# Double-buffered block rows with per-parity load semaphores, an earlier block load, and a respaced turn/convert/multiply schedule in both layers

A Trainium2 kernel in raw Bass, reviewed for correctness before it was run.

## The reference

~~~python
import numpy as np
import jax
import jax.numpy as jnp
def _softmax(x, axis=-1):
    return jax.nn.softmax(x, axis=axis)
def _gelu(x):
    return jax.nn.gelu(x, approximate=True)
def _silu(x):
    return jax.nn.silu(x)
def _sigmoid(x):
    return jax.nn.sigmoid(x)
def _layernorm(x, axis=-1, eps=1e-05):
    m = jnp.mean(x, axis=axis, keepdims=True)
    v = jnp.var(x, axis=axis, keepdims=True)
    return (x - m) / jnp.sqrt(v + eps)
def _scatter_add(tgt, idx, src, axis=0):
    return tgt.at[idx].add(src)
def _segment_sum(src, seg, n):
    return jax.ops.segment_sum(src, seg, n)
kernel_name = 'mk_rec_standalone_d1_rec_r8_ecd686'
def setup_inputs(seed: int=0):
    np.random.seed(seed)
    _w = jnp.asarray
    def _rec_inputs():
        import jax
        import jax.numpy as jnp
        _rk = jax.random.key(seed)
        r_x = jax.random.randint(jax.random.fold_in(_rk, 1), (2500,), 0, 2500, jnp.int32)
        return r_x
    r_x = _rec_inputs()
    def _L0_rec_setup():
        import jax, jax.numpy as jnp
        import numpy as np
        N_NODES = 2500
        N_EDGES = 40000
        D_EMB = 1024
        N_HID = 1024
        N_CLASS = 40
        def _spmm(row, col, val, x):
            msg = val[:, None] * x[col]
            return jax.ops.segment_sum(msg, row, num_segments=N_NODES)
        def _ngcf_layer(row, col, val, x, W1, W2):
            support = _spmm(row, col, val, x)
            return support @ W1 + support * x @ W2
        key = jax.random.key(seed)
        ks = jax.random.split(key, 10)
        x = jnp.arange(N_NODES, dtype=jnp.int64)
        edge_row = jax.random.randint(ks[0], (N_EDGES,), 0, N_NODES, dtype=jnp.int32)
        edge_col = jax.random.randint(ks[1], (N_EDGES,), 0, N_NODES, dtype=jnp.int32)
        edge_val = jax.random.uniform(ks[2], (N_EDGES,), dtype=jnp.float32)
        emb = jax.random.normal(ks[3], (N_NODES, D_EMB), dtype=jnp.float32) * 0.02
        s1 = 1.0 / np.sqrt(D_EMB)
        s2 = 1.0 / np.sqrt(N_HID)
        W1a = jax.random.normal(ks[4], (D_EMB, N_HID), dtype=jnp.float32) * s1
        W2a = jax.random.normal(ks[5], (D_EMB, N_HID), dtype=jnp.float32) * s1
        W1h = jax.random.normal(ks[6], (D_EMB, N_HID), dtype=jnp.float32) * s1
        W2h = jax.random.normal(ks[7], (D_EMB, N_HID), dtype=jnp.float32) * s1
        W1o = jax.random.normal(ks[8], (N_HID, N_CLASS), dtype=jnp.float32) * s2
        W2o = jax.random.normal(ks[9], (N_HID, N_CLASS), dtype=jnp.float32) * s2
        return {'x': x, 'edge_row': edge_row, 'edge_col': edge_col, 'edge_val': edge_val, 'emb': emb, 'W1a': W1a, 'W2a': W2a, 'W1h': W1h, 'W2h': W2h, 'W1o': W1o, 'W2o': W2o}
    _L0_rec_all = _L0_rec_setup()
    _L0_rec_in = {k: v for k, v in _L0_rec_all.items() if k in ('edge_row', 'edge_col', 'edge_val', 'emb', 'W1a', 'W2a', 'W1h', 'W2h', 'W1o', 'W2o')}
    del _L0_rec_all
    return {'r_x': r_x, 'L0_rec_edge_row': _L0_rec_in['edge_row'], 'L0_rec_edge_col': _L0_rec_in['edge_col'], 'L0_rec_edge_val': _L0_rec_in['edge_val'], 'L0_rec_emb': _L0_rec_in['emb'], 'L0_rec_W1a': _L0_rec_in['W1a'], 'L0_rec_W2a': _L0_rec_in['W2a'], 'L0_rec_W1h': _L0_rec_in['W1h'], 'L0_rec_W2h': _L0_rec_in['W2h'], 'L0_rec_W1o': _L0_rec_in['W1o'], 'L0_rec_W2o': _L0_rec_in['W2o']}
def reference(r_x, L0_rec_edge_row, L0_rec_edge_col, L0_rec_edge_val, L0_rec_emb, L0_rec_W1a, L0_rec_W2a, L0_rec_W1h, L0_rec_W2h, L0_rec_W1o, L0_rec_W2o):
    import jax
    import jax.numpy as jnp
    def _L0_rec_ref(x, edge_row, edge_col, edge_val, emb, W1a, W2a, W1h, W2h, W1o, W2o):
        import jax, jax.numpy as jnp
        import numpy as np
        N_NODES = 2500
        N_EDGES = 40000
        D_EMB = 1024
        N_HID = 1024
        N_CLASS = 40
        def _spmm(row, col, val, x):
            msg = val[:, None] * x[col]
            return jax.ops.segment_sum(msg, row, num_segments=N_NODES)
        def _ngcf_layer(row, col, val, x, W1, W2):
            support = _spmm(row, col, val, x)
            return support @ W1 + support * x @ W2
        h1 = jax.nn.relu(_ngcf_layer(edge_row, edge_col, edge_val, emb, W1a, W2a))
        h2 = jax.nn.relu(_ngcf_layer(edge_row, edge_col, edge_val, emb, W1h, W2h))
        out = _ngcf_layer(edge_row, edge_col, edge_val, h2, W1o, W2o)
        return jax.nn.log_softmax(out, axis=1)
    y = _L0_rec_ref(r_x, L0_rec_edge_row, L0_rec_edge_col, L0_rec_edge_val, L0_rec_emb, L0_rec_W1a, L0_rec_W2a, L0_rec_W1h, L0_rec_W2h, L0_rec_W1o, L0_rec_W2o)
    return y
_drawn_inputs = setup_inputs
def setup_inputs(seed=0):
    import zlib
    import numpy as np
    out = dict(_drawn_inputs(seed))
    spreads = {}
    factors = {'L0_rec_edge_val': 4.305,
     'L0_rec_emb': 3.361,
     'L0_rec_W1h': 3.345,
     'L0_rec_W2h': 8.0,
     'L0_rec_W2o': 8.0}
    for name, (base, spread) in spreads.items():
        noise = np.random.default_rng([zlib.crc32(name.encode()), seed]).standard_normal(out[name].shape)
        drawn = base * np.exp(spread * noise) if base else spread * noise
        out[name] = jnp.asarray(drawn.astype(out[name].dtype))
    for name, factor in factors.items():
        out[name] = (out[name] * factor).astype(out[name].dtype)
    return out
~~~

## The kernel before

This version passed the check below.

~~~python
from contextlib import ExitStack
import concourse.bass as bass
from concourse import mybir
DT = mybir.dt
F32, F32R, I32, BF16, F16 = DT.float32, DT.float32r, DT.int32, DT.bfloat16, DT.float16
ALU = mybir.AluOpType
ACT = mybir.ActivationFunctionType
AXIS = mybir.AxisListType
P = 128
N_NODES, N_EDGES, D, N_CLASS = 2500, 40000, 1024, 40
M = 125
BINS = N_NODES // M
EP = 125
EJ = N_EDGES // EP
TILE = 128
PAIR = 2 * TILE
PAIRS = (N_EDGES + BINS * (PAIR - 1)) // PAIR
RAW = 8
W_RAW = 4
MSG = (4, 8)
ROUND = RAW // 2
PAIRS = -(-PAIRS // ROUND) * ROUND
TILES = 2 * PAIRS
KC = D // P
HALF = 512
N_FIELDS = 5
GROUP = 8
COL_MID = N_NODES // 2
UNITS = (KC, KC // 2)
TURN = ({0: [0, 1], 1: [2], 2: [3], 3: [4], 4: [5], 5: [6], 6: [7]}, {0: [0, 1], 3: [2], 4: [3]})
CONVERT = ({0: [0, 1], 2: [2], 3: [3], 4: [4], 5: [5], 6: [6], 7: [7]}, {2: [0], 3: [1], 6: [2], 7: [3]})
MULTIPLY = ({1: [0], 2: [1], 3: [2], 4: [3], 5: [4], 6: [5], 7: [6]}, {4: [0], 5: [1], 7: [2]})
STARTS, EXTRAS = 0, 32
MAX_PAIR = PAIRS - 1
def ngcf_kernel(nc, edge_row, edge_col, edge_val, emb, w1h, w2h, w1o, w2o, out):
    h2 = nc.dram_tensor("h2", (N_NODES, D), F32, kind="Internal").ap()
    sources = [emb, h2]
    source_blocks = [t.rearrange("(b p) d -> b p d", p=M) for t in sources]
    h2_blocks = source_blocks[1]
    with ExitStack() as ctx:
        def sb(name, shape, dt):
            return ctx.enter_context(nc.sbuf_tensor(name, shape, dt))
        def sem(name):
            return ctx.enter_context(nc.semaphore(name))
        slot_val = sb("slot_val", [P, TILES], F32)
        slot_row = sb("slot_row", [P, TILES], F32)
        slot_col = sb("slot_col", [P, TILES + RAW], I32)
        gather_idx = sb("gather_idx", [P, RAW], I32)
        iota_row = sb("iota_row", [P, P], F32)
        row_hot = sb("row_hot", [P, 2, P], F32R)
        ident = sb("ident", [P, P], F32)
        table = sb("table", [P, 64], I32)
        stat = sb("stat", [P, 2, BINS], F32)
        def layer_sb(memory, layer):
            def named(name, shape, dt):
                return memory.enter_context(nc.sbuf_tensor(f"{name}{layer}", shape, dt))
            with nc.sbuf_tensor(f"raw{layer}", [P, RAW, D], F32) as raw:
                pass
            return (raw, named("msg_lo", [P, RAW, D], F32R),
                    named("msg_hi", [P, MSG[layer], D], F32R),
                    named("support", [P, D], F32),
                    named("block", [P, D], F32))
        hidden = ExitStack()
        w_hi = hidden.enter_context(nc.sbuf_tensor("w_hi", [P, 2 * KC, D], F32R))
        w_lo = hidden.enter_context(nc.sbuf_tensor("w_lo", [P, 2 * KC, D], F32R))
        with ExitStack() as binning:
            def bin_sb(name, shape, dt):
                return binning.enter_context(nc.sbuf_tensor(name, shape, dt))
            w_raw = bin_sb("w_raw", [P, W_RAW, D], F32)
            edge = bin_sb("edge", [P, 8, EJ], F32)
            edge_16 = bin_sb("edge_16", [P, N_FIELDS + 1, EJ], F16)
            hot_hi = bin_sb("hot_hi", [P, 2, GROUP, TILES], F16)
            hot_place = bin_sb("hot_place", [P, P, GROUP], F16)
            hot_lo = bin_sb("hot_lo", [P, 2, N_FIELDS, P, GROUP], F16)
            iota_place = bin_sb("iota_place", [P, P, GROUP], F16)
            iota_hi = bin_sb("iota_hi", [P, TILES], F16)
            lower = bin_sb("lower", [P, P], F32)
            ones = bin_sb("ones", [P, P], F32)
            bin_stat = bin_sb("bin_stat", [P, 6, BINS], F32)
            bin_int = bin_sb("bin_int", [P, BINS], I32)
        e_row_i, e_col_i = edge[0:EP, 0].bitcast(I32), edge[0:EP, 1].bitcast(I32)
        e_pos_i, e_tmp_i = e_row_i, e_col_i
        e_val, e_rowf, e_bin, e_ind, e_scan, e_tmp = (edge[0:EP, n] for n in range(2, 8))
        e_rank, e_hi = e_rowf, e_ind
        fields_bf, fields_f16 = edge_16[0:EP, 0:3].bitcast(BF16), edge_16[0:EP, 3:5]
        e_rloc, e_colc, e_lo = (edge_16[0:EP, n] for n in range(3, 6))
        with hidden:
            memory_0 = layer_sb(hidden, 0)
            h_sb = hidden.enter_context(nc.sbuf_tensor("h_sb", [P, D], F32))
            conv_hi = hidden.enter_context(nc.sbuf_tensor("conv_hi", [P, 2, 2, P], F32R))
            conv_lo = hidden.enter_context(nc.sbuf_tensor("conv_lo", [P, 2, 2, P], F32R))
        memory_1 = layer_sb(ctx, 1)
        conv_f32 = sb("conv_f32", [P, 2, 4, P], F32)
        w_out = sb("w_out", [P, 2, KC, N_CLASS], F32)
        logits_sb = sb("logits", [P, BINS, N_CLASS], F32)
        exps_sb = sb("exps", [P, BINS, N_CLASS], F32)
        raws, msgs_lo, msgs_hi, supports, blocks = zip(memory_0, memory_1)
        h_out, logits, exps = h_sb[0:M], logits_sb[0:M], exps_sb[0:M]
        ps = ctx.enter_context(nc.psum_tensor("ps", [P, 8, HALF], F32))
        BASE_BANK, FIELD_BANK = 0, 1
        SUM_BANK, OUT_BANK, T_BANK = (0, 2), 4, 6
        edges_in, consts_ready, counts_ready, base_ready = (
            sem("edges_in"), sem("consts_ready"), sem("counts_ready"), sem("base_ready"))
        place_ready, hot_ready, hot_used, slots_ready = (
            sem("place_ready"), sem("hot_ready"), sem("hot_used"), sem("slots_ready"))
        w_in = [sem(f"w_in{s}") for s in range(W_RAW)]
        w_hi_ready, w_lo_ready, w_out_in = sem("w_hi_ready"), sem("w_lo_ready"), sem("w_out_in")
        dve_step = sem("dve_step")
        LAYERS = (0, 1)
        def both(name):
            return [sem(f"{name}{layer}") for layer in LAYERS]
        row_in = [[sem(f"row_in{layer}_{s}") for s in range(RAW)] for layer in LAYERS]
        idx_copied, gathered = both("idx_copied"), both("gathered")
        gathers_begun, copies_begun = both("gathers_begun"), both("copies_begun")
        msg_hi_ready, msg_lo_ready, row_hot_ready = both("msg_hi_ready"), both("msg_lo_ready"), both("row_hot_ready")
        slot_free = both("slot_free")
        block_in, support_ready, product_ready = both("block_in"), both("support_ready"), both("product_ready")
        turned, conv_hi_ready, conv_lo_ready = both("turned"), both("conv_hi_ready"), sem("conv_lo_ready")
        unit_done, out_ready = both("unit_done"), both("out_ready")
        h2_stored = sem("h2_stored")
        soft_step, exp_ready, ln_ready, result_ready, stored = (
            sem("soft_step"), sem("exp_ready"), sem("ln_ready"), sem("result_ready"), sem("stored"))
        def bin_bounds(eng, b):
            first = eng.value_load(table[0:1, bass.ds(STARTS + b, 1)], min_val=0, max_val=MAX_PAIR)
            extra = eng.value_load(table[0:1, bass.ds(EXTRAS + b, 1)], min_val=0, max_val=MAX_PAIR)
            return first, extra
        def total_pairs(eng):
            return eng.value_load(table[0:1, STARTS + BINS:STARTS + BINS + 1], min_val=2 * ROUND, max_val=PAIRS)
        def portion(eng, first, extra, c, pair):
            lo = eng.snap(first + 1 + ((extra * c + KC - 1) >> 3))
            hi = eng.snap(first + 1 + ((extra * (c + 1) + KC - 1) >> 3))
            with eng.If(lo < hi):
                with eng.Fori(lo, hi) as i:
                    pair(i.with_bounds(min_val=1, max_val=MAX_PAIR))
        def unit_chunks(layer, u):
            size = KC // UNITS[layer]
            return range(u * size, (u + 1) * size)
        def turned_unit(layer, u):
            n = 2 * KC // UNITS[layer]
            return ps[:, T_BANK + u % 2, 0:n * P].rearrange("p (s m) -> p s m", s=n)[:, :, 0:M]
        block_ctx = ctx.enter_context(nc.Block())
        @block_ctx.sync
        def _(sp):
            sp.dma_start(e_row_i, edge_row.rearrange("(p j) -> p j", p=EP)).then_inc(edges_in, 16)
            sp.dma_start(e_col_i, edge_col.rearrange("(p j) -> p j", p=EP)).then_inc(edges_in, 16)
            sp.dma_start(e_val, edge_val.rearrange("(p j) -> p j", p=EP)).then_inc(edges_in, 16)
            for q in range(2 * KC):
                if q >= W_RAW:
                    sp.wait_ge(w_lo_ready, q - W_RAW + 1)
                w = (w1h, w2h)[q // KC]
                c = q % KC
                sp.dma_start(w_raw[:, q % W_RAW, :], w[c * P:(c + 1) * P, :]).then_inc(w_in[q % W_RAW], 16)
            sp.wait_ge(slots_ready, 1)
            total = total_pairs(sp)
            for layer in LAYERS:
                if layer == 1:
                    sp.wait_ge(h2_stored, 16 * BINS)
                    for k, w in enumerate((w1o, w2o)):
                        sp.dma_start(w_out[:, k], w.rearrange("(c p) k -> p c k", p=P)).then_inc(w_out_in, 16)
                with sp.Fori(0, total, RAW // 2) as i:
                    for s in range(RAW):
                        sp.wait_ge(row_in[layer][s], i * (32 // RAW) + 16)
                        sp.sem_inc(gathered[layer], 1)
            sp.wait_ge(result_ready, 1)
            sp.dma_start(out.rearrange("(b p) k -> p b k", p=M), logits).then_inc(stored, 16)
            sp.wait_ge(stored, 16)
        @block_ctx.gpsimd
        def _(pool):
            nc.gpsimd.iota(iota_row[:], pattern=[[1, P]], base=0, channel_multiplier=0,
                           allow_small_or_imprecise_dtypes=True).then_inc(consts_ready, 1)
            nc.gpsimd.iota(iota_place[:], pattern=[[1, P], [0, GROUP]], base=0, channel_multiplier=0,
                           allow_small_or_imprecise_dtypes=True).then_inc(consts_ready, 1)
            nc.gpsimd.iota(iota_hi[:], pattern=[[1, TILES]], base=0, channel_multiplier=0,
                           allow_small_or_imprecise_dtypes=True).then_inc(consts_ready, 1)
            nc.gpsimd.memset(ones[:], 1.0).then_inc(consts_ready, 1)
            pool.wait_ge(consts_ready, 4)
            nc.gpsimd.affine_select(out=lower[:], in_=ones[:], compare_op=ALU.is_gt, fill=0.0, base=0,
                                    pattern=[[1, P]], channel_multiplier=-1).then_inc(consts_ready, 1)
            nc.gpsimd.affine_select(out=ident[:], in_=ones[:], compare_op=ALU.is_equal, fill=0.0, base=0,
                                    pattern=[[1, P]], channel_multiplier=-1).then_inc(consts_ready, 1)
            for q in range(2 * KC):
                pool.wait_ge(w_hi_ready, q + 1)
                nc.gpsimd.tensor_tensor(w_lo[:, q, :], w_raw[:, q % W_RAW, :], w_hi[:, q, :].bitcast(F32),
                                        ALU.subtract).then_inc(w_lo_ready, 1)
            pool.wait_ge(w_lo_ready, 2 * KC)
            pool.wait_ge(slots_ready, 1)
            total = total_pairs(pool)
            for layer in LAYERS:
                if layer == 1:
                    pool.wait_ge(idx_copied[0], total + 1)
                    pool.sem_inc(copies_begun[layer], 1)
                    pool.wait_ge(h2_stored, 16 * BINS)
                source = sources[layer]
                ahead = RAW // 2
                def copy_idx(i, h):
                    nc.gpsimd.tensor_copy(gather_idx[:, 2 * h:2 * h + 2],
                                          slot_col[:, bass.ds(i * 2, 2)]).then_inc(idx_copied[layer], 1)
                def gather_pair(i, h):
                    pool.wait_ge(idx_copied[layer], i + 1)
                    for s in range(2):
                        if not isinstance(i, int):
                            pool.wait_ge(slot_free[layer], i * 2 + s + 1 + MSG[layer] - RAW)
                        pool.sem_inc(gathers_begun[layer], 1)
                        nc.gpsimd.indirect_dma_start(
                            out=raws[layer][:, 2 * h + s, :], out_offset=None, in_=source,
                            in_offset=bass.IndirectOffsetOnAxis(ap=gather_idx[:, 2 * h + s:2 * h + s + 1], axis=0),
                        ).then_inc(row_in[layer][2 * h + s], 16)
                    if not isinstance(i, int) or i >= ahead - 1:
                        pool.wait_ge(gathered[layer], (i + 1 - ahead) * 2 + 2)
                        pool.sem_inc(copies_begun[layer], 1)
                        copy_idx(i + 1, (h + 1) % ahead)
                for h in range(ahead):
                    copy_idx(h, h)
                for h in range(ahead):
                    gather_pair(h, h)
                with pool.Fori(ahead, total, ahead) as i:
                    i = i.with_bounds(min_val=ahead, max_val=PAIRS - ahead)
                    for h in range(ahead):
                        gather_pair(i + h, h)
        @block_ctx.scalar
        def _(act):
            nc.scalar.preload_act_table_set("natural_log_exp_and_others")
            for q in range(2 * KC):
                act.wait_ge(w_in[q % W_RAW], 16 * (q // W_RAW + 1))
                nc.scalar.activation(w_hi[:, q, :], w_raw[:, q % W_RAW, :], ACT.Copy).then_inc(w_hi_ready, 1)
            act.wait_ge(slots_ready, 1)
            for layer in LAYERS:
                raw, msg_hi, support, block = raws[layer], msgs_hi[layer], supports[layer][0:M], blocks[layer][0:M]
                def load_block(w):
                    act.dma_start(block, source_blocks[layer][bass.ds(w, 1)].rearrange("o p d -> (o p) d")
                                  ).then_inc(block_in[layer], 16)
                def pair(i):
                    slot = act.snap((i & (MSG[layer] // 2 - 1)) * 2)
                    raw_slot = act.snap((i & (RAW // 2 - 1)) * 2)
                    for s in range(2):
                        act.wait_ge(gathered[layer], i * 2 + s + 1)
                        act.wait_ge(slot_free[layer], i * 2 + s + 1)
                        nc.scalar.activation(msg_hi[:, bass.ds(slot + s, 1), :].rearrange("p o d -> p (o d)"),
                                             raw[:, bass.ds(raw_slot + s, 1), :].rearrange("p o d -> p (o d)"),
                                             ACT.Copy, scale=slot_val[:, bass.ds(i * 2 + s, 1)],
                                             ).then_inc(msg_hi_ready[layer], 1)
                def convert(w, u):
                    q = w * UNITS[layer] + u
                    act.wait_ge(turned[layer], q + 1)
                    if not isinstance(q, int) or q >= 2:
                        act.wait_ge(unit_done[layer], q - 1)
                    nc.scalar.activation((conv_hi, conv_f32)[layer][:, u % 2, :, 0:M], turned_unit(layer, u),
                                         ACT.Copy).then_inc(conv_hi_ready[layer], 1)
                def finish(w):
                    act.wait_ge(unit_done[layer], (w + 1) * UNITS[layer])
                    if layer == 0:
                        if not isinstance(w, int) or w >= 1:
                            act.wait_ge(h2_stored, w * 16)
                        nc.scalar.activation(h_out, ps[0:M, OUT_BANK:OUT_BANK + 2, :].rearrange("p n d -> p (n d)"),
                                             ACT.Relu).then_inc(out_ready[layer], 1)
                    else:
                        nc.scalar.activation(logits[:, bass.ds(w, 1), :].rearrange("p o k -> p (o k)"),
                                             ps[0:M, OUT_BANK, 0:N_CLASS], ACT.Copy).then_inc(out_ready[layer], 1)
                def store(w):
                    if layer == 0:
                        act.wait_ge(out_ready[layer], w + 1)
                        act.dma_start(h2_blocks[bass.ds(w, 1)].rearrange("o p d -> (o p) d"), h_out
                                      ).then_inc(h2_stored, 16)
                def leave(b, parity, end, later):
                    act.wait_ge(slot_free[layer], end * 2 + MSG[layer])
                    if later:
                        act.wait_ge(turned[layer], (b - 1) * UNITS[layer])
                    nc.scalar.activation(
                        support, ps[0:M, SUM_BANK[1 - parity]:SUM_BANK[1 - parity] + 2, :].rearrange("p n d -> p (n d)"),
                        ACT.Copy).then_inc(support_ready[layer], 1)
                def step(b, parity, sums=True, multiplies=True):
                    w = b - 1
                    later = not isinstance(b, int) or b >= 2
                    if sums:
                        first, extra = bin_bounds(act, b)
                        pair(first)
                    end = first if sums else total_pairs(act)
                    if multiplies:
                        leave(b, parity, end, later)
                    for c in range(KC):
                        if sums:
                            portion(act, first, extra, c, pair)
                        if multiplies:
                            for u in CONVERT[layer].get(c, []):
                                convert(w, u)
                            if c == 0 and later:
                                finish(w - 1)
                            if c == 1 and later:
                                store(w - 1)
                    if multiplies and sums:
                        load_block(b)
                if layer == 1:
                    act.wait_ge(h2_stored, 16 * BINS)
                load_block(0)
                step(0, 0, multiplies=False)
                step(1, 1)
                with act.Fori(2, BINS, 2) as b:
                    b = b.with_bounds(min_val=2, max_val=BINS - 2)
                    step(b, 0)
                    step(b + 1, 1)
                step(BINS, 0, sums=False)
                finish(BINS - 1)
                store(BINS - 1)
            act.wait_ge(soft_step, 2)
            nc.scalar.activation(exps, logits, ACT.Exp).then_inc(exp_ready, 1)
            act.wait_ge(soft_step, 3)
            nc.scalar.activation(stat[0:M, 1, :], stat[0:M, 0, :], ACT.Ln).then_inc(ln_ready, 1)
        @block_ctx.vector
        def _(dve):
            steps = [0]
            def then(ins):
                steps[0] += 1
                ins.then_inc(dve_step, 1)
                dve.wait_ge(dve_step, steps[0])
            for layer in LAYERS:
                dve.sem_inc(slot_free[layer], MSG[layer])
            dve.wait_ge(edges_in, 48)
            for k in range(3):
                then(nc.vector.tensor_copy(fields_bf[:, k], e_val))
                if k < 2:
                    then(nc.vector.tensor_tensor(e_val, e_val, fields_bf[:, k], ALU.subtract))
            nc.vector.tensor_scalar(e_colc, e_col_i, -float(COL_MID), None, ALU.add)
            then(nc.vector.tensor_copy(e_rowf, e_row_i))
            then(nc.vector.tensor_scalar(e_bin, e_rowf, float(M), None, ALU.is_ge))
            for b in range(2, BINS):
                then(nc.vector.scalar_tensor_tensor(out=e_bin, in0=e_rowf, scalar=float(M * b), in1=e_bin,
                                                    op0=ALU.is_ge, op1=ALU.add))
            then(nc.vector.scalar_tensor_tensor(out=e_rloc, in0=e_bin, scalar=-float(M), in1=e_rowf,
                                                op0=ALU.mult, op1=ALU.add))
            then(nc.vector.memset(e_rank, 0.0))
            count = bin_stat[0:EP, 0, :]
            dve.wait_ge(consts_ready, 6)
            ones_row = ones[0:EP, 0:1].broadcast_to([EP, EJ])
            for b in range(BINS):
                then(nc.vector.tensor_scalar(e_ind, e_bin, float(b), None, ALU.is_equal))
                then(nc.vector.tensor_tensor_scan(e_scan, ones_row, e_ind, 0.0, ALU.mult, ALU.add))
                nc.vector.tensor_copy(count[:, b:b + 1], e_scan[:, EJ - 1:EJ])
                then(nc.vector.tensor_tensor(e_tmp, e_ind, e_scan, ALU.mult))
                then(nc.vector.tensor_tensor(e_rank, e_rank, e_tmp, ALU.add))
            dve.sem_inc(counts_ready, 1)
            dve.wait_ge(base_ready, 1)
            base = ps[0:EP, BASE_BANK, 0:BINS]
            totals = ps[:, BASE_BANK, 64:64 + BINS]
            pairs, incl, first, last = (bin_stat[:, k, :] for k in range(1, 5))
            off = bin_stat[0:EP, 5, :]
            then(nc.vector.tensor_scalar(bin_int[:], totals, float(PAIR - 1), None, ALU.add))
            then(nc.vector.tensor_scalar(bin_int[:], bin_int[:], 8, None, ALU.logical_shift_right))
            then(nc.vector.tensor_scalar(pairs, bin_int[:], 1.0, None, ALU.max))
            then(nc.vector.tensor_tensor_scan(incl, ones[:, 0:1].broadcast_to([P, BINS]), pairs, 0.0, ALU.mult, ALU.add))
            then(nc.vector.tensor_tensor(first, incl, pairs, ALU.subtract))
            then(nc.vector.tensor_scalar(bin_int[:, 0:1], incl[:, BINS - 1:BINS], float(ROUND - 1), None, ALU.add))
            then(nc.vector.tensor_scalar(bin_int[:, 0:1], bin_int[:, 0:1], -ROUND, None, ALU.bitwise_and))
            then(nc.vector.tensor_copy(incl[:, BINS - 1:BINS], bin_int[:, 0:1]))
            then(nc.vector.tensor_tensor(last, incl, first, ALU.subtract))
            nc.vector.tensor_copy(table[:, STARTS:STARTS + BINS], first)
            nc.vector.tensor_copy(table[:, STARTS + BINS:STARTS + BINS + 1], incl[:, BINS - 1:BINS])
            then(nc.vector.tensor_scalar(table[:, EXTRAS:EXTRAS + BINS], last, -1.0, None, ALU.add))
            then(nc.vector.scalar_tensor_tensor(out=off, in0=first[0:EP], scalar=float(PAIR), in1=base,
                                                op0=ALU.mult, op1=ALU.add))
            then(nc.vector.tensor_scalar(off, off, -1.0, None, ALU.add))
            for b in range(BINS):
                then(nc.vector.tensor_scalar(e_tmp, e_bin, float(b), off[:, b:b + 1], ALU.is_equal, ALU.mult))
                then(nc.vector.tensor_tensor(e_rank, e_rank, e_tmp, ALU.add))
            then(nc.vector.tensor_copy(e_pos_i, e_rank))
            then(nc.vector.tensor_scalar(e_tmp_i, e_pos_i, 7, None, ALU.logical_shift_right))
            then(nc.vector.tensor_copy(e_hi, e_tmp_i))
            then(nc.vector.tensor_scalar(e_tmp_i, e_pos_i, TILE - 1, None, ALU.bitwise_and))
            then(nc.vector.tensor_copy(e_lo, e_tmp_i))
            def hots(g, s, free):
                if free:
                    dve.wait_ge(hot_used, g - 1)
                if not isinstance(g, int) or g >= 1:
                    dve.wait_ge(hot_ready, g)
                columns = bass.ds(g * GROUP, GROUP)
                def by_place(values):
                    return values.unsqueeze(1).broadcast_to([EP, P, GROUP])
                nc.vector.tensor_tensor(hot_place[0:EP], iota_place[0:EP], by_place(e_lo[:, columns]),
                                        ALU.is_equal).then_inc(place_ready, 1)
                for u in range(GROUP):
                    nc.vector.tensor_scalar(hot_hi[0:EP, s, u, :], iota_hi[0:EP, :], e_hi[:, bass.ds(g * GROUP + u, 1)],
                                            None, ALU.is_equal)
                dve.wait_ge(place_ready, g + 1)
                for f in range(N_FIELDS):
                    to = hot_lo[0:EP, s, f]
                    last = nc.vector.tensor_tensor(
                        to.bitcast(BF16) if f < 3 else to, hot_place[0:EP],
                        by_place((fields_bf[:, f] if f < 3 else fields_f16[:, f - 3])[:, columns]), ALU.mult)
                last.then_inc(hot_ready, 1)
            for g in range(2):
                hots(g, g % 2, False)
            with dve.Fori(2, EJ // GROUP, 2) as g:
                g = g.with_bounds(min_val=2, max_val=EJ // GROUP - 2)
                for u in range(2):
                    hots(g + u, u, True)
            dve.wait_ge(hot_used, EJ // GROUP)
            slot_field = [ps[:, FIELD_BANK + f, 0:TILES] for f in range(N_FIELDS)]
            then(nc.vector.tensor_copy(slot_val[:], slot_field[0]))
            then(nc.vector.tensor_tensor(slot_val[:], slot_val[:], slot_field[1], ALU.add))
            then(nc.vector.tensor_tensor(slot_val[:], slot_val[:], slot_field[2], ALU.add))
            then(nc.vector.tensor_copy(slot_row[:], slot_field[3]))
            nc.vector.memset(slot_col[:, TILES:], 0)
            nc.vector.tensor_scalar(slot_col[:, 0:TILES], slot_field[4], float(COL_MID), None, ALU.add).then_inc(slots_ready, 1)
            for layer in LAYERS:
                raw, msg_lo, msg_hi = raws[layer], msgs_lo[layer], msgs_hi[layer]
                support, block = supports[layer][0:M], blocks[layer][0:M]
                def pair(i):
                    slot = dve.snap((i & (MSG[layer] // 2 - 1)) * 2)
                    raw_slot = dve.snap((i & (RAW // 2 - 1)) * 2)
                    for s in range(2):
                        dve.wait_ge(msg_hi_ready[layer], i * 2 + s + 1)
                        nc.vector.scalar_tensor_tensor(
                            out=msg_lo[:, bass.ds(raw_slot + s, 1), :].rearrange("p o d -> p (o d)"),
                            in0=raw[:, bass.ds(raw_slot + s, 1), :].rearrange("p o d -> p (o d)"),
                            scalar=slot_val[:, bass.ds(i * 2 + s, 1)],
                            in1=msg_hi[:, bass.ds(slot + s, 1), :].rearrange("p o d -> p (o d)").bitcast(F32),
                            op0=ALU.mult, op1=ALU.subtract).then_inc(msg_lo_ready[layer], 1)
                    for s in range(2):
                        dve.wait_ge(slot_free[layer], i * 2 + s + MSG[layer] - 1)
                        nc.vector.tensor_scalar(row_hot[:, s, :], iota_row[:], slot_row[:, bass.ds(i * 2 + s, 1)],
                                                None, ALU.is_equal).then_inc(row_hot_ready[layer], 1)
                def convert(w, u):
                    dve.wait_ge(conv_hi_ready[layer], w * UNITS[layer] + u + 1)
                    nc.vector.tensor_tensor(conv_lo[:, u % 2, :, 0:M], turned_unit(layer, u),
                                            conv_hi[:, u % 2, :, 0:M].bitcast(F32),
                                            ALU.subtract).then_inc(conv_lo_ready, 1)
                def step(b, parity, sums=True, multiplies=True):
                    if sums:
                        first, extra = bin_bounds(dve, b)
                        pair(first)
                    if multiplies:
                        dve.wait_ge(support_ready[layer], b)
                        dve.wait_ge(block_in[layer], b * 16)
                        nc.vector.tensor_tensor(block, support, block, ALU.mult).then_inc(product_ready[layer], 1)
                    for c in range(KC):
                        if sums:
                            portion(dve, first, extra, c, pair)
                        if multiplies:
                            if layer == 0:
                                for u in CONVERT[layer].get(c, []):
                                    convert(b - 1, u)
                if layer == 0:
                    dve.wait_ge(dve_step, steps[0])
                    dve.wait_ge(slots_ready, 1)
                step(0, 0, multiplies=False)
                step(1, 1)
                with dve.Fori(2, BINS, 2) as b:
                    b = b.with_bounds(min_val=2, max_val=BINS - 2)
                    step(b, 0)
                    step(b + 1, 1)
                step(BINS, 0, sums=False)
            dve.wait_ge(out_ready[1], BINS)
            maxima = stat[0:M, 0, :]
            nc.vector.tensor_reduce(maxima, logits, AXIS.X, ALU.max).then_inc(soft_step, 1)
            dve.wait_ge(soft_step, 1)
            nc.vector.tensor_tensor(logits, logits, maxima.unsqueeze(2).broadcast_to([M, BINS, N_CLASS]),
                                    ALU.subtract).then_inc(soft_step, 1)
            dve.wait_ge(exp_ready, 1)
            nc.vector.tensor_reduce(maxima, exps, AXIS.X, ALU.add).then_inc(soft_step, 1)
            dve.wait_ge(ln_ready, 1)
            nc.vector.tensor_tensor(logits, logits, stat[0:M, 1, :].unsqueeze(2).broadcast_to([M, BINS, N_CLASS]),
                                    ALU.subtract).then_inc(result_ready, 1)
        @block_ctx.tensor
        def _(pe):
            pe.wait_ge(consts_ready, 6)
            pe.wait_ge(counts_ready, 1)
            nc.tensor.matmul(ps[0:EP, BASE_BANK, 0:BINS], lower[0:EP, 0:EP], bin_stat[0:EP, 0, :], start=True, stop=True)
            nc.tensor.matmul(ps[:, BASE_BANK, 64:64 + BINS], ones[0:EP, :], bin_stat[0:EP, 0, :],
                             start=True, stop=True).then_inc(base_ready, 1)
            def scatter(g, s, first):
                pe.wait_ge(hot_ready, g + 1)
                for u in range(GROUP):
                    for f in range(N_FIELDS):
                        hot = hot_lo[0:EP, s, f, :, u]
                        last = nc.tensor.matmul(ps[:, FIELD_BANK + f, 0:TILES], hot.bitcast(BF16) if f < 3 else hot,
                                                hot_hi[0:EP, s, u, :], start=first and u == 0, stop=True,
                                                skip_group_check=True)
                last.then_inc(hot_used, 1)
            for g in range(2):
                scatter(g, g % 2, g == 0)
            with pe.Fori(2, EJ // GROUP, 2) as g:
                for u in range(2):
                    scatter(g + u, u, False)
            pe.wait_ge(slots_ready, 1)
            for layer in LAYERS:
                msg_hi, msg_lo = msgs_hi[layer], msgs_lo[layer]
                support, block = supports[layer][0:M], blocks[layer][0:M]
                def pair(i, parity, start):
                    slot = pe.snap((i & (MSG[layer] // 2 - 1)) * 2)
                    lo_slot = pe.snap((i & (RAW // 2 - 1)) * 2)
                    for s in range(2):
                        pe.wait_ge(msg_lo_ready[layer], i * 2 + s + 1)
                        pe.wait_ge(row_hot_ready[layer], i * 2 + s + 1)
                        for part, at in ((msg_hi, slot), (msg_lo, lo_slot)):
                            for n in range(2):
                                last = nc.tensor.matmul(
                                    ps[:, SUM_BANK[parity] + n, :], row_hot[:, s, :],
                                    part[:, bass.ds(at + s, 1), n * HALF:(n + 1) * HALF].rearrange("p o d -> p (o d)"),
                                    start=start and s == 0 and part is msg_hi, stop=True, skip_group_check=True)
                        last.then_inc(slot_free[layer], 1)
                conv_ready = (conv_lo_ready, conv_hi_ready[1])[layer]
                def turn(w, u):
                    q = w * UNITS[layer] + u
                    if not isinstance(q, int) or q >= 2:
                        pe.wait_ge(conv_ready, q - 1)
                    for k, (c, rows) in enumerate((c, rows) for c in unit_chunks(layer, u) for rows in (support, block)):
                        last = nc.tensor.transpose(ps[:, T_BANK + u % 2, k * P:k * P + M],
                                                   rows[:, c * P:(c + 1) * P], ident[0:M, 0:M])
                    last.then_inc(turned[layer], 1)
                def multiply(w, u):
                    pe.wait_ge(conv_ready, w * UNITS[layer] + u + 1)
                    if u == 0 and (not isinstance(w, int) or w >= 1):
                        pe.wait_ge(out_ready[layer], w)
                    for k, (c, of) in enumerate((c, of) for c in unit_chunks(layer, u) for of in range(2)):
                        if layer == 0:
                            hi, lo = conv_hi[:, u % 2, k, 0:M], conv_lo[:, u % 2, k, 0:M]
                            for x, y in ((hi, w_hi), (hi, w_lo), (lo, w_hi)):
                                for n in range(2):
                                    last = nc.tensor.matmul(
                                        ps[0:M, OUT_BANK + n, :], x, y[:, of * KC + c, n * HALF:(n + 1) * HALF],
                                        start=c == 0 and of == 0 and x is hi and y is w_hi, stop=True, skip_group_check=True)
                        else:
                            last = nc.tensor.matmul(ps[0:M, OUT_BANK, 0:N_CLASS], conv_f32[:, u % 2, k, 0:M],
                                                    w_out[:, of, c, :], start=c == 0 and of == 0, stop=True,
                                                    skip_group_check=True)
                    last.then_inc(unit_done[layer], 1)
                def step(b, parity, sums=True, multiplies=True):
                    if sums:
                        first, extra = bin_bounds(pe, b)
                        if not isinstance(b, int) or b >= 2:
                            pe.wait_ge(support_ready[layer], b - 1)
                        pair(first, parity, True)
                    if not isinstance(b, int) or b >= 2:
                        multiply(b - 2, UNITS[layer] - 1)
                    for c in range(KC):
                        if sums:
                            portion(pe, first, extra, c, lambda i: pair(i, parity, False))
                        if multiplies:
                            if c == 0:
                                pe.wait_ge(support_ready[layer], b)
                                pe.wait_ge(product_ready[layer], b)
                            for u in MULTIPLY[layer].get(c, []):
                                multiply(b - 1, u)
                            for u in TURN[layer].get(c, []):
                                turn(b - 1, u)
                if layer == 0:
                    pe.wait_ge(w_lo_ready, 2 * KC)
                else:
                    pe.wait_ge(w_out_in, 32)
                step(0, 0, multiplies=False)
                step(1, 1)
                with pe.Fori(2, BINS, 2) as b:
                    b = b.with_bounds(min_val=2, max_val=BINS - 2)
                    step(b, 0)
                    step(b + 1, 1)
                step(BINS, 0, sums=False)
                multiply(BINS - 1, UNITS[layer] - 1)
_INS = ["L0_rec_edge_row", "L0_rec_edge_col", "L0_rec_edge_val", "L0_rec_emb",
        "L0_rec_W1h", "L0_rec_W2h", "L0_rec_W1o", "L0_rec_W2o"]
def kernel(**inputs):
    import numpy as np
    import concourse.bacc as bacc
    from concourse.bass_utils import run_bass_kernel_spmd
    nc = bacc.Bacc("TRN2", target_bir_lowering=False, num_devices=1)
    arrays, args = {}, []
    for name in _INS:
        a = np.ascontiguousarray(inputs[name])
        arrays[f"in_{name}"] = a
        args.append(nc.dram_tensor(f"in_{name}", a.shape, mybir.dt.from_np(a.dtype), kind="ExternalInput").ap())
    out = nc.dram_tensor("out", (N_NODES, N_CLASS), F32, kind="ExternalOutput").ap()
    ngcf_kernel(nc, *args, out)
    return run_bass_kernel_spmd(nc, [arrays], core_ids=[0]).results[0]["out"]
~~~

## The change

The kernel overlaps the neighbour sums of bin `b` with the transposes, conversions and products of bin `b-1`. This version gives the block rows two slots chosen by the parity of the bin. The load of bin `b` can then start right after `leave`, instead of at the end of the step. It also respaces the conversions and products over the eight portions of a step, and moves `finish` and `store` one portion later, so that Scalar, Vector and Tensor wait less on each other.

~~~diff
--- before.py
+++ after.py
@@ -26,11 +26,11 @@
 N_FIELDS = 5
 GROUP = 8
 COL_MID = N_NODES // 2
 UNITS = (KC, KC // 2)
-TURN = ({0: [0, 1], 1: [2], 2: [3], 3: [4], 4: [5], 5: [6], 6: [7]}, {0: [0, 1], 3: [2], 4: [3]})
-CONVERT = ({0: [0, 1], 2: [2], 3: [3], 4: [4], 5: [5], 6: [6], 7: [7]}, {2: [0], 3: [1], 6: [2], 7: [3]})
-MULTIPLY = ({1: [0], 2: [1], 3: [2], 4: [3], 5: [4], 6: [5], 7: [6]}, {4: [0], 5: [1], 7: [2]})
+TURN = ({0: [0, 1], 1: [2], 2: [3], 3: [4], 4: [5], 5: [6], 6: [7]}, {0: [0, 1], 2: [2], 4: [3]})
+CONVERT = ({1: [0], 2: [1], 3: [2], 4: [3], 5: [4], 6: [5], 7: [6, 7]}, {1: [0], 3: [1], 5: [2], 7: [3]})
+MULTIPLY = ({1: [0], 2: [1], 3: [2], 4: [3], 5: [4], 6: [5], 7: [6]}, {2: [0], 4: [1], 6: [2]})
 STARTS, EXTRAS = 0, 32
 MAX_PAIR = PAIRS - 1
 def ngcf_kernel(nc, edge_row, edge_col, edge_val, emb, w1h, w2h, w1o, w2o, out):
     h2 = nc.dram_tensor("h2", (N_NODES, D), F32, kind="Internal").ap()
@@ -58,9 +58,9 @@
                 pass
             return (raw, named("msg_lo", [P, RAW, D], F32R),
                     named("msg_hi", [P, MSG[layer], D], F32R),
                     named("support", [P, D], F32),
-                    named("block", [P, D], F32))
+                    named("block", [P, 2, D], F32))
         hidden = ExitStack()
         w_hi = hidden.enter_context(nc.sbuf_tensor("w_hi", [P, 2 * KC, D], F32R))
         w_lo = hidden.enter_context(nc.sbuf_tensor("w_lo", [P, 2 * KC, D], F32R))
         with ExitStack() as binning:
@@ -113,9 +113,10 @@
         idx_copied, gathered = both("idx_copied"), both("gathered")
         gathers_begun, copies_begun = both("gathers_begun"), both("copies_begun")
         msg_hi_ready, msg_lo_ready, row_hot_ready = both("msg_hi_ready"), both("msg_lo_ready"), both("row_hot_ready")
         slot_free = both("slot_free")
-        block_in, support_ready, product_ready = both("block_in"), both("support_ready"), both("product_ready")
+        block_in = [[sem(f"block_in{layer}_{parity}") for parity in range(2)] for layer in LAYERS]
+        support_ready, product_ready = both("support_ready"), both("product_ready")
         turned, conv_hi_ready, conv_lo_ready = both("turned"), both("conv_hi_ready"), sem("conv_lo_ready")
         unit_done, out_ready = both("unit_done"), both("out_ready")
         h2_stored = sem("h2_stored")
         soft_step, exp_ready, ln_ready, result_ready, stored = (
@@ -225,11 +226,11 @@
                 nc.scalar.activation(w_hi[:, q, :], w_raw[:, q % W_RAW, :], ACT.Copy).then_inc(w_hi_ready, 1)
             act.wait_ge(slots_ready, 1)
             for layer in LAYERS:
                 raw, msg_hi, support, block = raws[layer], msgs_hi[layer], supports[layer][0:M], blocks[layer][0:M]
-                def load_block(w):
-                    act.dma_start(block, source_blocks[layer][bass.ds(w, 1)].rearrange("o p d -> (o p) d")
-                                  ).then_inc(block_in[layer], 16)
+                def load_block(w, parity):
+                    act.dma_start(block[:, parity], source_blocks[layer][bass.ds(w, 1)].rearrange("o p d -> (o p) d")
+                                  ).then_inc(block_in[layer][parity], 16)
                 def pair(i):
                     slot = act.snap((i & (MSG[layer] // 2 - 1)) * 2)
                     raw_slot = act.snap((i & (RAW // 2 - 1)) * 2)
                     for s in range(2):
@@ -276,23 +277,23 @@
                         pair(first)
                     end = first if sums else total_pairs(act)
                     if multiplies:
                         leave(b, parity, end, later)
+                        if sums:
+                            load_block(b, parity)
                     for c in range(KC):
                         if sums:
                             portion(act, first, extra, c, pair)
                         if multiplies:
+                            if c == 1 and later:
+                                finish(w - 1)
                             for u in CONVERT[layer].get(c, []):
                                 convert(w, u)
-                            if c == 0 and later:
-                                finish(w - 1)
-                            if c == 1 and later:
+                            if c == 2 and later:
                                 store(w - 1)
-                    if multiplies and sums:
-                        load_block(b)
                 if layer == 1:
                     act.wait_ge(h2_stored, 16 * BINS)
-                load_block(0)
+                load_block(0, 0)
                 step(0, 0, multiplies=False)
                 step(1, 1)
                 with act.Fori(2, BINS, 2) as b:
                     b = b.with_bounds(min_val=2, max_val=BINS - 2)
@@ -428,10 +429,11 @@
                         first, extra = bin_bounds(dve, b)
                         pair(first)
                     if multiplies:
                         dve.wait_ge(support_ready[layer], b)
-                        dve.wait_ge(block_in[layer], b * 16)
-                        nc.vector.tensor_tensor(block, support, block, ALU.mult).then_inc(product_ready[layer], 1)
+                        dve.wait_ge(block_in[layer][1 - parity], b * 8 + 8 * parity)
+                        rows = block[:, 1 - parity]
+                        nc.vector.tensor_tensor(rows, support, rows, ALU.mult).then_inc(product_ready[layer], 1)
                     for c in range(KC):
                         if sums:
                             portion(dve, first, extra, c, pair)
                         if multiplies:
@@ -497,13 +499,13 @@
                                     part[:, bass.ds(at + s, 1), n * HALF:(n + 1) * HALF].rearrange("p o d -> p (o d)"),
                                     start=start and s == 0 and part is msg_hi, stop=True, skip_group_check=True)
                         last.then_inc(slot_free[layer], 1)
                 conv_ready = (conv_lo_ready, conv_hi_ready[1])[layer]
-                def turn(w, u):
+                def turn(w, parity, u):
                     q = w * UNITS[layer] + u
                     if not isinstance(q, int) or q >= 2:
                         pe.wait_ge(conv_ready, q - 1)
-                    for k, (c, rows) in enumerate((c, rows) for c in unit_chunks(layer, u) for rows in (support, block)):
+                    for k, (c, rows) in enumerate((c, rows) for c in unit_chunks(layer, u) for rows in (support, block[:, parity])):
                         last = nc.tensor.transpose(ps[:, T_BANK + u % 2, k * P:k * P + M],
                                                    rows[:, c * P:(c + 1) * P], ident[0:M, 0:M])
                     last.then_inc(turned[layer], 1)
                 def multiply(w, u):
@@ -540,9 +542,9 @@
                                 pe.wait_ge(product_ready[layer], b)
                             for u in MULTIPLY[layer].get(c, []):
                                 multiply(b - 1, u)
                             for u in TURN[layer].get(c, []):
-                                turn(b - 1, u)
+                                turn(b - 1, 1 - parity, u)
                 if layer == 0:
                     pe.wait_ge(w_lo_ready, 2 * KC)
                 else:
                     pe.wait_ge(w_out_in, 32)
~~~

## The check

The check is the build for the chip, then a run in the instruction-level simulator with its race detector on. The run must end, and the outputs must be finite and agree with the reference within bounds. The ways it can end:

A. it passes
B. a data race: two accesses to the same memory (SBUF, PSUM or DRAM) that nothing orders, a PSUM bank conflict among them
C. a semaphore race: a wait that different increments can meet, or an increment or clear that is not ordered with a wait and can change what the wait sees
D. deadlock or hang: instructions wait on each other for ever, whether the build finds the cycle, the simulator stops, or the run times out
E. NaN or inf turns up in an output or on the way
F. wrong values: finite, but they differ from the reference by more than the check allows
G. a read of memory that was never written or still holds another tile's data, or an access out of bounds
H. the build refuses the kernel: no space, an operand or instruction that the hardware rules do not allow, or a check of the builder such as low-precision accumulation
I. the chip stops the program with an error

## The review, before the run

**Block slots.** `load_block(b, parity)` overwrites the slot that held bin `b-2`.
- Its earlier users are the load, Vector's in-place product and the transposes of bin `b-2`. `leave` has just waited on `turned >= (b-1)*UNITS`, which covers every unit of bins 0 to `b-2`. `turned` follows `product_ready`, which follows `block_in`.
- For `b = 1` there is no wait, but slot 1 is fresh.
- PE reads `block[:, parity]` with `1 - parity` passed in, which is the parity of bin `b-1`. Vector uses the same slot.

**`block_in` counts.** Vector waits for `b * 8 + 8 * parity` on the semaphore of `1 - parity`.
- `b=1` gives 16 (first load of slot 0) and `b=2` gives 16 (first load of slot 1).
- `b=3` and `b=4` give 32, and `b=20` gives 160 (tenth load of slot 1). All match.
- The next load on a semaphore starts only after the previous one was consumed, so two loads never share a count.

**Deadlock, layer 0.** Every engine runs portion `c` before the unit work of `c`.
- Unit `u` is turned at stage `u-1` (units 0 and 1 at stage 0), converted at `u+1` (unit 7 at 7) and multiplied at `u+1` (unit 7 early in the next step).
- `convert` needs `unit_done >= q-1`. Unit `u-2` was multiplied at stage `u-1`. Unit 7 needs unit 5, multiplied at stage 6.
- `turn` needs `conv_ready >= q-1`. Turn 2 at stage 1 needs conversion 0 at stage 1, and turn 7 at stage 6 needs conversion 5 at stage 6. Neither conversion waits for that turn.
- Across the step boundary, turns 0 and 1 need old units 6 and 7, both converted at stage 7.

**Deadlock, layer 1.** Conversions sit at 1, 3, 5, 7 and products at 2, 4, 6 and the next step.
- Turn 2 at stage 2 needs conversion 0 (stage 1). Turn 3 at stage 4 needs conversion 1 (stage 3).
- Conversion 2 needs product 0 (stage 2), and conversion 3 needs product 1 (stage 4).
- All units are covered once.

**`finish` before `convert` at `c == 1`.** `finish(b-2)` needs the last product of bin `b-2`. PE issues it before portion 0, and its conversion was done at stage 7 of the previous step. PE's `multiply(b-1, 0)` needs `out_ready`, which Scalar raises before converting unit 0. No cycle. `h_out` is still guarded by `h2_stored >= w*16`, and `store` follows one stage later.

**PSUM.** T banks are reused only after `conv_ready`, which in layer 0 follows both the Scalar and Vector reads. OUT banks are guarded by `unit_done` and `out_ready`, SUM banks by `support_ready`. None of these waits changed.

**SBUF space.** Persistent tensors take 6752 bytes per partition and the two weight tensors 131072. Layer 0 memory grows from 65536 to 69632, for a peak of 207456. The binning phase already reached 206416. The Trainium skill's SBUF page gives about 208 KiB usable, 212992 bytes.

**Moved aliases.** This place deserves the least trust. The extra 4096 bytes push `h_sb`, `conv_hi` and `conv_lo` up.
- `conv_hi` (203360–205408) now covers part of `iota_place`, all of `iota_hi` and `lower`, and the head of `ones`. `conv_lo` covers the rest of `ones`, `bin_stat` and `bin_int`.
- Pool's writes and reads of these end before `consts_ready` 6. PE's reads end before `base_ready`. Vector waits for both, finishes its own reads, then raises `slots_ready`.
- Scalar waits for `slots_ready` before any layer 0 work, and so does Vector, the writer of `conv_lo`.
- Slot 1 of `block0` lies in `hot_lo`, covered by `hot_used`, then `slots_ready`.
- Layer 1 tensors end at 97632, still inside the weight region (to 137824). Their first writers are ordered behind `h2_stored >= 16 * BINS`.

**Shapes and numerics.** `block[:, parity]` is `[125, 1024]`, matching the DMA, product and transpose operands. Register waits such as `b * 8 + 0` take forms already in use. The semaphore total is near 71. Accumulation order and start flags are unchanged, so results should match the earlier version.

Chances: A 90%, B 3%, C 1%, D 3%, E 0.5%, F 1%, G 0.5%, H 1%, I 0%.

Forecast: A

## The result

The version passed the check.

## An earlier try

An earlier version of this change failed with a semaphore race:

~~~text
SemaphoreRace: DVE (I-7357) waits for semaphore $148 block_in0 >= 16, which can be met by Activation (I-596) (incremented it to 16) and also by Activation (I-1349) (incremented it to 32): on hardware the wait may pass after either.
~~~

From that version to this one:

~~~diff
--- before.py
+++ after.py
@@ -114,7 +114,8 @@
         gathers_begun, copies_begun = both("gathers_begun"), both("copies_begun")
         msg_hi_ready, msg_lo_ready, row_hot_ready = both("msg_hi_ready"), both("msg_lo_ready"), both("row_hot_ready")
         slot_free = both("slot_free")
-        block_in, support_ready, product_ready = both("block_in"), both("support_ready"), both("product_ready")
+        block_in = [[sem(f"block_in{layer}_{parity}") for parity in range(2)] for layer in LAYERS]
+        support_ready, product_ready = both("support_ready"), both("product_ready")
         turned, conv_hi_ready, conv_lo_ready = both("turned"), both("conv_hi_ready"), sem("conv_lo_ready")
         unit_done, out_ready = both("unit_done"), both("out_ready")
         h2_stored = sem("h2_stored")
@@ -228,7 +229,7 @@
                 raw, msg_hi, support, block = raws[layer], msgs_hi[layer], supports[layer][0:M], blocks[layer][0:M]
                 def load_block(w, parity):
                     act.dma_start(block[:, parity], source_blocks[layer][bass.ds(w, 1)].rearrange("o p d -> (o p) d")
-                                  ).then_inc(block_in[layer], 16)
+                                  ).then_inc(block_in[layer][parity], 16)
                 def pair(i):
                     slot = act.snap((i & (MSG[layer] // 2 - 1)) * 2)
                     raw_slot = act.snap((i & (RAW // 2 - 1)) * 2)
@@ -429,7 +430,7 @@
                         pair(first)
                     if multiplies:
                         dve.wait_ge(support_ready[layer], b)
-                        dve.wait_ge(block_in[layer], b * 16)
+                        dve.wait_ge(block_in[layer][1 - parity], b * 8 + 8 * parity)
                         rows = block[:, 1 - parity]
                         nc.vector.tensor_tensor(rows, support, rows, ALU.mult).then_inc(product_ready[layer], 1)
                     for c in range(KC):
~~~

## Which parts matter

Each of these was run through the same check:

- the change without its part at lines 62 to 117 (from `named("block", [P, D], F32))`) of the kernel before: was refused by the build ("AssertionError: in_.size() = 128000, out.size() = 125 in_.shape = (125, 1024), out.shape = (125,) /   line 571, in kernel: ngcf_kernel(nc, *args, out) /   line 220, in ngcf_kernel: @block_ctx.scalar")

## Why

**Load counts, the part an earlier try decides.** The load of bin `b` is now issued straight after `leave` in step `b`. Vector waits in that same step for the load of bin `b-1`.

In the kernel before, `load_block(b)` came after the conversions. Those wait on `turned`, which follows `product_ready`, which follows Vector's wait, so only one load was outstanding against a wait. The early load removes that order.

The earlier try kept one semaphore per layer and was refused. Its wait `block_in0 >= 16` is `b * 16` with `b = 1`. The first load brings the count to 16 and the second to 32, and either could meet the wait.

The split into `block_in[layer][parity]` restores the order:
- The load of bin `b+2` is the next one on the semaphore of bin `b`. It follows `act.wait_ge(turned[layer], (b - 1) * UNITS[layer])` evaluated in step `b+2`, which is `(b+1) * UNITS` and covers every unit of bins 0 to `b`.
- Those transposes follow `product_ready`, so Vector has already passed its wait for bin `b`.

The thresholds `b * 8 + 8 * parity` fit: `b = 1` and `b = 2` give 16, `b = 3` and `b = 4` give 32, and `b = 19` and `b = 20` give 160, ten loads on each semaphore. Omitting `8 * parity` would ask for 8 at `b = 1`, a count that on a chip can be reached before the rows have landed (not run).

**Block slots.** The same `turned` wait protects the data. Step `b` overwrites the slot of bin `b-2`, whose transposes are all finished. Vector uses `block[:, 1 - parity]`, and Tensor receives `1 - parity` through `turn(b - 1, 1 - parity, u)`. Passing `parity` there would transpose the slot being loaded (not run).

**Shape and index belong together.** The run without the part at lines 62 to 117 was refused with `out.shape = (125,)`. On a two-dimensional tile, `block[:, parity]` names a single column. That part also holds the semaphore lists, but the build stopped before they could matter.

**The schedule.** Every engine does portion `c` before the unit work of `c`. In layer 0, conversion `u` sits at stage `u+1` for units 0 to 6. It needs turn `u` and product `u-2`, both due by stage `u-1`, except that turn 0 is at stage 0. Conversion 7 at stage 7 needs turn 7 and product 5, both at stage 6. Each product or turn needs a conversion from its own stage or earlier.

In layer 1, turn 3 at stage 4 needs conversion 1 at stage 3, and conversion 3 at stage 7 needs product 1 at stage 4. Placing a product one stage before its conversion would hold Tensor on work that Scalar reaches only after another portion. That portion itself waits on `slot_free`, so a cycle could close once its slots run out (not run).

`finish` at `c == 1` precedes Scalar's conversion of unit 0. Its last product is issued by Tensor before portion 0. `multiply(b-1, 0)` still waits for `out_ready`.

**Space.** The layer 0 peak is 207456 bytes per partition, up from 203360, and the binning phase already reached 206416. `conv_hi` and `conv_lo` move onto constants and bin statistics. Their writers, Scalar and Vector, both wait for `slots_ready` first.

**Not settled.** The earlier try shows only its first failure. No run isolates the schedule tables, the `finish` and `store` moves, or the moved addresses. These rest on reading and on the pass.

## On a chip

Nothing shown ran on a chip or measured whether the new spacing is faster. The Trainium skill's page on DMA says that a hardware-generated DMA raises its semaphore by 16 minus its engine count at once. By that page's divisor rule 125 rows use 5 engines, so two loads sharing one semaphore could show 22 before either landed, which the split semaphores rule out together with the `turned` wait.

## The review in hindsight

The forecast was right. The deciding step was: "The next load on a semaphore starts only after the previous one was consumed, so two loads never share a count." It rests on the `turned` wait in `leave`, which the review had already traced for the slots, and it is exactly the property the earlier try lacked. The thresholds were also worked out at `b = 1`, 2, 3, 4 and 20 instead of being taken on trust.

Two small remarks remain. The review gave its least trust to the moved aliases, while the earlier try shows that the load count was a delicate place too. Asking what a single semaphore would do once the load moved ahead of Vector's wait would have shown this from the diff alone.

It also said, rightly, that slot 1 of the layer 0 block lies in `hot_lo`. By its own layout slot 0 does too: the block spans bytes 191072 to 199264, and `hot_lo` spans 181600 to 202080. The ordering it gave, `hot_used` and then `slots_ready`, covers both.

## What to carry to other kernels

When a load is moved ahead of the wait for the load before it, so that both can be in flight, and that wait counts only the earlier load, a second data slot is not enough: the completion counts need separating as well, here by one semaphore per slot, as the refused earlier try shows. For each semaphore split in this way, find the wait that keeps its next increment behind the consumer of the last one, and work out the thresholds for the first, second and last trips. When a tile gains a slot dimension, change the tile and every index together, since the run with the new indices on the old shape was refused by the build.
